# A change to a kernel

A Trainium2 kernel in Tile. Each change is traced through the code before it is run; then its result is given, and at the end why.

## The inputs

The reference program's inputs, by name, type and shape:

~~~text
x: float32 [1, 256, 512]
ctx_2048: float32 [1, 4096, 512]
L0_xattn_wq: float32 [512, 2048]
L0_xattn_wk: float32 [512, 512]
L0_xattn_wv: float32 [512, 512]
L0_xattn_wo: float32 [2048, 512]
L0_xattn_wk_ctx: float32 [512, 512]
L0_xattn_wv_ctx: float32 [512, 512]
L0_xattn_q_norm_w: float32 [128]
L0_xattn_k_norm_w: float32 [128]
L0_attn_W_in: float32 [2320, 512]
L0_attn_conv_w: float32 [1280, 4]
L0_attn_conv_b: float32 [1280]
L0_attn_dt_bias: float32 [16]
L0_attn_A_log: float32 [16]
L0_attn_D: float32 [16]
L0_attn_norm_weight: float32 [1024]
L0_attn_W_out: float32 [512, 1024]
L0_ffn_gate_w: float32 [512, 32]
L0_ffn_wg: float32 [32, 512, 192]
L0_ffn_wu: float32 [32, 512, 192]
L0_ffn_wd: float32 [32, 192, 512]
L0_ffn_sg: float32 [512, 384]
L0_ffn_su: float32 [512, 384]
L0_ffn_sd: float32 [384, 512]
~~~

## The kernel

This version passes the check below. Parts that the changes do not touch are left out, as marked.

~~~python
from contextlib import ExitStack, nullcontext
import numpy as np
import concourse.bass as bass
import concourse.tile as tile
from concourse import mybir
from concourse.ap import dram_disjoint_views
from concourse.masks import make_identity
from concourse._compat import with_exitstack
FP = mybir.dt.float32
U32 = mybir.dt.uint32
I32 = mybir.dt.int32
AF = mybir.ActivationFunctionType
# ... lines 13 to 15 left out
P = 128
L = 256
NT = L // P
DM = 512
KD = DM // P
# ... lines 21 to 40 left out
NE = 32
# ... lines 42 to 46 left out
NP = NE // 2
WGU = KD * 2 * FE
WEX = WGU + DM
NHELD = 6
FIXED = 8
# ... lines 52 to 63 left out
def perceiver_layer(ctx: ExitStack, tc: tile.TileContext, a: dict, out: bass.AP):
    nc = tc.nc
    V, S, G, TE = nc.vector, nc.scalar, nc.gpsimd, nc.tensor
    early = ctx.enter_context(tc.tile_pool(name="early", bufs=1))
    const = ctx.enter_context(tc.tile_pool(name="const", bufs=1))
    nw = const.tile([1, 2, HD], FP, name="nw")
    S.dma_start(nw, a["norm_ws"].unsqueeze(0))
    x_sb = const.tile([P, NT, DM], FP, name="x_sb")
# ... lines 72 to 81 left out
    nc.sync.dma_start(x_sb, a["x"].rearrange("(t p) d -> p t d", p=P))
# ... lines 83 to 86 left out
    V.tensor_reduce(nb, nw, AX.X, ALU.max, apply_absolute_value=True)
# ... lines 88 to 100 left out
    xg = tc.dram_tile((NE * L, DM), FP, name="xg")
    ye = tc.dram_tile((ZROW + P, DM), FP, name="ye")
    ye2 = tc.dram_tile((NE * L + P, DM), FP, name="ye2")
# ... lines 104 to 113 left out
    def layer(ctx, bounded):
# ... lines 115 to 118 left out
        xn = keep.tile([P, NT, DM], FP, name="xn")
# ... lines 120 to 159 left out
        def layernorm(t):
            st = small.tile([P, 6], FP, tag="bn", name="bn")
            V.bn_stats(st, x_sb[:, t, :])
# ... lines 163 to 166 left out
            V.tensor_scalar(xn[:, t, :], x_sb[:, t, :], mv[:, 0:1], rs, ALU.subtract, ALU.mult)
# ... lines 168 to 177 left out
        actx = ctx.enter_context(ExitStack())
# ... lines 179 to 237 left out
        def context_pieces(c):
            ct = ctx_tiles.pop(c)
            v, r, raws, key_transpose, _ = context_tiles(c)
# ... lines 241 to 258 left out
        def fast_weights(sums):
# ... lines 260 to 263 left out
            for n, t in zip(("T1", "T2", "T4"), sums):
# ... lines 265 to 267 left out
        def fast_steps(c, behind=None):
# ... lines 269 to 283 left out
            def row(j):
# ... lines 285 to 287 left out
                part = lambda s: (lambda k: s[:, j, k, :])
# ... lines 289 to 301 left out
                def p6():
                    m["y"] = bank()
                    product(m["y"], part(S2), by(T2))
# ... lines 305 to 308 left out
                def p7():
                    product(m["y"], part(S3), T3, False)
                    V.tensor_tensor(u3, m["y"], u3, ALU.add)
                def p5():
                    m["z"] = bank()
                    product(m["z"], part(S1), by(T1))
# ... lines 315 to 321 left out
                def p3():
                    product(m["z"], part(S4), w22, False)
# ... lines 324 to 329 left out
            first, then = row(1), row(0)
            with tc.issue_after(behind) if behind else nullcontext():
                sums()
            if bounded:
                return first + then
            return first + then[0:2] + [turn(3)] + then[2:3] + [turn(1)] + then[3:] + [turn(2), turn(0)]
# ... lines 336 to 338 left out
        def rope_table(tb, w):
            half = lambda i: slice(i * HALF, (i + 1) * HALF)
# ... lines 341 to 406 left out
        def clear(n):
# ... lines 408 to 410 left out
            zeros(xg[e0 * P:e1 * P, :].rearrange("(e p) d -> p e d", p=P),
                  xn[:, 0:1, :].to_broadcast([P, e1 - e0, DM]))
# ... lines 413 to 424 left out
        heads4 = lambda g: slice(g * REP, (g + 1) * REP)
        def keys_of(s, t):
            return list(range(t + 1)) if s == 0 else list(range(CK // P)) if s == 1 else [1, 3, 2, 0]
        def bounded_attention(beside):
# ... lines 429 to 436 left out
            def scores(s, g, t, n):
                kT, _, r = kv[s]
# ... lines 439 to 457 left out
            def values(s, g, t, n, pr):
                _, v, _ = kv[s]
                keys = keys_of(s, t)
                i, last = keys[n], n == len(keys) - 1
                if n == 0:
                    outs[g, t] = ps_o.tile([P, REP * P], FP, tag="o", name="oT")
                TE.matmul(outs[g, t], v[:, i, g * HD:(g + 1) * HD], pr, start=(n == 0), stop=last)
                if last:
# ... lines 466 to 513 left out
        def general_attention():
            with ExitStack() as gctx:
# ... lines 516 to 529 left out
                for s in range(NC + 1):
# ... lines 531 to 536 left out
                    kT, v, _ = kv[s]
                    st = {k: stp.tile([P, NU], FP, tag=k, name=f"g{k}") for k in ("m", "neg", "l", "corr", "sum")}
                    stats[s] = st
                    for t in range(NT):
                        nk = len(keys_of(s, t))
                        width = nk * P
                        for hp in range(NH // 2):
                            i0 = t * NH + hp * 2
                            cols = slice(i0, i0 + 2)
# ... lines 546 to 550 left out
                            if s == 0:
                                V.tensor_tensor(sc[:, :, width - P:width], sc[:, :, width - P:width],
                                                cmask.unsqueeze(1).to_broadcast([P, 2, P]), ALU.add)
                                V.tensor_reduce(st["m"][:, cols], sc[:, :, :width], AX.X, ALU.max)
                            else:
                                mx = small.tile([P, 2], FP, tag="mx", name="mx")
                                V.tensor_reduce(mx, sc[:, :, :width], AX.X, ALU.max)
                                V.tensor_tensor(st["m"][:, cols], stats[s - 1]["m"][:, cols], mx, ALU.max)
                            V.tensor_scalar(st["neg"][:, cols], st["m"][:, cols], -SCALE, None, ALU.mult)
# ... lines 560 to 564 left out
                            if s > 0:
                                d = small.tile([P, 2], FP, tag="d", name="d")
                                V.tensor_tensor(d, stats[s - 1]["m"][:, cols], st["m"][:, cols], ALU.subtract)
                                S.activation(st["corr"][:, cols], d, AF.Exp, scale=SCALE)
# ... lines 569 to 612 left out
        def mamba_memory():
# ... lines 614 to 618 left out
            off = [krp.tile([P, REP, HD], FP, tag="kn", name="off") for _ in range(2)]
# ... lines 620 to 622 left out
            for t, (tag, shape) in enumerate((("kT", [P, NKV, CK]), ("v", [P, CK // P, NKV * HD]))):
# ... lines 624 to 626 left out
                m.update({(n, t): v for n, v in zip(names, sm)})
# ... lines 628 to 638 left out
        tok = lambda t: slice(t * P, (t + 1) * P)
        def project_out(t):
            def piece(j):
# ... lines 642 to 645 left out
                if j == 3:
                    V.tensor_tensor(x_sb[:, t, :], m["ps_o", t], x_sb[:, t, :], ALU.add)
# ... lines 648 to 728 left out
        def tokens_back(t):
            xc, xt, xdt = m["xc", t], m["xt"][:, t, :], m["xdt"][:, t, :]
            def piece(q):
# ... lines 732 to 734 left out
                cols = slice(q * 512, (q + 1) * 512)
                S.copy(xt[:, cols], tp)
                V.tensor_tensor(heads(xdt[:, cols]), heads(xt[:, cols]),
# ... lines 738 to 750 left out
                m["py", t, j] = py = ps_o.tile([P, REP * P], FP, tag="o", name="ps_yd")
# ... lines 752 to 755 left out
        def state():
# ... lines 757 to 760 left out
            for j in range(2):
                cols = slice(j * 512, (j + 1) * 512)
                G.tensor_tensor(heads(m["xdd"][:, cols]), heads(m["xdt"][:, 0, cols]),
                                m["decay", 0][:, j * 8:j * 8 + 8].unsqueeze(2).to_broadcast([P, 8, SP]), ALU.mult)
                ps = bank("ps_s0")
                TE.matmul(ps, b0, m["xdd"][:, cols], start=True, stop=True)
                S.copy(m["s0"][:, cols], ps)
        def carried(t):
            def piece(j):
                cols = slice(j * 512, (j + 1) * 512)
                po = bank("ps_off")
                TE.matmul(po, m["xc", t][:, XCT - 1, :], m["s0"][:, cols], start=True, stop=True)
# ... lines 773 to 776 left out
        def assemble(t):
            y, zs = m["y", t], m["zs"][:, t, :]
            for j in range(2):
                cols = slice(j * 512, (j + 1) * 512)
                G.tensor_tensor(heads(y[:, cols]), heads(m["xt"][:, t, cols]),
                                d_bc[:, j * 8:j * 8 + 8].unsqueeze(2).to_broadcast([P, 8, SP]), ALU.mult)
                if t > 0:
                    G.tensor_tensor(y[:, cols], y[:, cols], m["off", t, j], ALU.add)
            for j in range(2):
                cols = slice(j * 512, (j + 1) * 512)
                V.tensor_tensor(y[:, cols], m["py", t, j], y[:, cols], ALU.add)
                V.tensor_tensor(y[:, cols], y[:, cols], zs[:, cols], ALU.mult)
# ... lines 789 to 800 left out
        def mamba_out(t):
# ... lines 802 to 804 left out
            V.scalar_tensor_tensor(x_sb[:, t, :], ps, m["ry", t], x_sb[:, t, :], ALU.mult, ALU.add)
            return layernorm(t)
        def routing_memory():
            r = carve(lacc[:, 1], (P,), (P,), (NE,), (NT, NE), (NT, NE), (NT, NE), (NT, NE), (NT, NE), (NT, 8), (NT, 8),
                      (NT, TOPK), (NT, TOPK), (NT,), (NT * TOPK, NE), (FT, L), (1,), (1,), (1,), (1,), (NE,), (NE,), (NE,))
            names = ("iota", "before", "first", "gate", "ev", "mask", "rank", "dst", "m8", "idx", "rowf", "w8", "den", "hot", "act",
                     "p", "free", "key", "pos", "keys", "at", "less")
            m.update(zip(names, r))
            m["hot"] = m["hot"].rearrange("p (t k) e -> p t k e", t=NT)
            G.iota(m["iota"], pattern=[[1, P]], base=0, channel_multiplier=0, allow_small_or_imprecise_dtypes=True)
            V.tensor_scalar(m["first"], m["iota"][:, 0:NE], float(P), None, ALU.mult)
            G.iota(m["p"], pattern=[[0, 1]], base=0, channel_multiplier=1, allow_small_or_imprecise_dtypes=True)
            V.tensor_scalar(m["free"], m["p"], float(FIXED), None, ALU.is_ge)
            V.tensor_tensor(m["before"], upper, ident, ALU.subtract)
# ... lines 819 to 849 left out
        def places():
            mask, first, pos, key, keys, at, less = (m[n] for n in ("mask", "first", "pos", "key", "keys", "at", "less"))
            few, n, low = slice(0, NE), NE - FIXED, slice(FIXED, NE)
# ... lines 853 to 872 left out
            V.tensor_scalar(first[:, low], at[:, low], float(P), float(FIXED * P), ALU.mult, ALU.add)
            V.tensor_scalar(less[:, low], at[:, low], wide, 0.0, ALU.subtract, ALU.max)
            V.scalar_tensor_tensor(first[:, low], less[:, low], -float(HALFP), first[:, low], ALU.mult, ALU.add)
# ... lines 876 to 883 left out
        def result_rows():
# ... lines 885 to 889 left out
            V.tensor_tensor(dst, dst, by_tile(m["first"]), ALU.add)
# ... lines 891 to 895 left out
        def place_rows():
            n, w = NE - FIXED, WIDE - FIXED
            p, half = m["p"], lambda i: slice(i * HALFP, (i + 1) * HALFP)
# ... lines 899 to 923 left out
        def shared_hidden(t):
            def product():
                m["sh_ps"] = [bank("ps_sgu")[:, 0:FSH] for _ in range(2)]
# ... lines 927 to 937 left out
        def shared_down(t):
# ... lines 939 to 941 left out
            V.tensor_tensor(x_sb[:, t, :], ps, x_sb[:, t, :], ALU.add)
        held, rests, weights = [], [], {}
# ... lines 944 to 960 left out
        def load_pair(n, behind=None):
            if n < NP:
# ... lines 963 to 965 left out
        def hold(*tiles, behind=None):
            for tl in tiles:
# ... lines 968 to 993 left out
        chans, silu = zip(*(channels(t) for t in range(NT)))
# ... lines 995 to 1005 left out
        sd, gw = carve(kv[NC][0], (FT, DM), (KD, NE))
        nc.sync.dma_start(sd, a["sd"].rearrange("(j p) n -> p j n", p=P))
        S.dma_start(gw, a["gate_w"].rearrange("(k p) e -> p k e", p=P))
        rests.extend(carve(kv[NC][1], *[(DM,)] * 4) + carve(oacc, (KD * 2 * FSH,), (DM,), (DM,))[1:])
# ... lines 1010 to 1073 left out
        def gather(src, rows, t, *rings):
            got = []
            for k in range(TOPK):
                pool, tag = rings[k % len(rings)]
                yk = pool.tile([P, DM], FP, tag=tag, name="yk")
# ... lines 1079 to 1082 left out
        def add(got, t, ks=range(TOPK)):
            for k in ks:
                yk = got[k]
                V.scalar_tensor_tensor(x_sb[:, t, :], yk, m["w8"][:, t, k:k + 1], x_sb[:, t, :], ALU.mult, ALU.add)
        class Rounds:
            def __init__(self, ctx, weights):
# ... lines 1089 to 1091 left out
                self.ps_x, self.ps_gu = pool("ps_x", 2, space=PSUM), pool("ps_gu", 2, space=PSUM)
# ... lines 1093 to 1101 left out
                return 2 if 2 * n < WIDE else 1
            def fetch(self, n, r0=None):
                if r0 is None and 2 * n < FIXED:
                    r0 = [(2 * n + i) * L for i in range(2)]
                for i in range(self.blocks(n) if r0 is None else 2):
                    to = self.rows[n, i] = self.e4.tile([P, DM], FP, tag="xg", name="xg_sb")
                    if r0 is not None:
                        nc.sync.dma_start(to, xg[r0[i]:r0[i] + P, :])
                    else:
                        first, s = NE - FIXED + (NE - FIXED) // 2, 2 * n - FIXED
                        rows_at(to, xg, first + (s + i if 2 * n < WIDE else WIDE - FIXED + (2 * n - WIDE) // 2))
            def turn(self, n, blocks=None):
                for i in range(blocks or self.blocks(n)):
                    tp = self.ps_x.tile([P, KD, P], FP, tag="x", name="xgTp")
                    src = self.rows.pop((n, i))
                    for k in range(KD):
                        TE.transpose(tp[:, k, :], src[:, k * P:(k + 1) * P], ident)
                    self.xgT[n, i] = self.e4.tile([P, KD, P], FP, tag="xgT", name="xgT")
                    V.tensor_copy(self.xgT[n, i], tp)
            def down_weights(self, n):
                first, second, rest = self.weights[n]
                return first[:, WGU:], second[:, WGU:], rest
            half = staticmethod(lambda i: slice(i * HALFP, (i + 1) * HALFP))
            def gate_up_halves(self, n):
                ps = self.ps_gu.tile([P, 2 * FE], FP, tag="gu", name="ps_egu")
                xT = self.xgT.pop((n, 0))
                w = [self.weights[n][i][:, 0:WGU].rearrange("p (k n) -> p k n", k=KD) for i in range(2)]
                for k in range(KD):
                    for i in range(2):
                        TE.matmul(ps[self.half(i)], xT[:, k, self.half(i)], w[i][:, k, :], start=(k == 0), stop=(k == KD - 1))
                si = self.e2.tile([P, FE], FP, tag="si", name="si")
                S.activation(si, ps[:, 0:FE], AF.Silu)
                hid = self.hid[n] = self.zeroed[n % 2]
                V.tensor_tensor(hid[:, 0:P], si[:, 0:P], ps[:, FE:FE + P], ALU.mult)
                for i in range(2):
                    h = self.half(i)
                    self.done[n] = V.tensor_tensor(hid[h, P + i * REST:P + (i + 1) * REST], si[h, P:FE], ps[h, FE + P:], ALU.mult).ins
            def turn_hidden_halves(self, n):
                tp = self.ps_t.tile([P, 2, P], FP, tag="t", name="hidTp")
                h = self.hid.pop(n)
                for j in range(2):
                    TE.transpose(tp[:, j, :], h[:, j * P:(j + 1) * P], ident)
                self.hidT[n] = self.e2.tile([P, 2, P], FP, tag="hidT", name="hidT")
                S.copy(self.hidT[n], tp)
            def down_halves(self, n, to):
                wd = self.down_weights(n)
                h = self.hidT.pop(n)
                ps = self.ps_ye.tile([P, DM], FP, tag="ye", name="ps_ye")
                for i in range(2):
                    TE.matmul(ps[self.half(i)], h[:, 0, self.half(i)], wd[i], start=True, stop=False)
                TE.matmul(ps, h[:, 1, :], wd[2], start=False, stop=True)
                y = self.e4.tile([P, DM], FP, tag="y", name="y_sb")
                S.copy(y, ps)
                nc.scalar.dma_start(to[self.row0(n):self.row0(n) + P, :], y)
            def spread_halves(self, n, by):
                h = self.hid.pop(n)
                whole = [pool.tile([P, 2, L], FP, tag=tag, name=name) for pool, tag, name in
                         ((self.ps_t, "t", "hid_sp"), (self.ps_ye, "ye", "rest_sp"))]
                for i in range(2):
                    TE.matmul(whole[i][:, 0, :], h[self.half(i), 0:P], by[self.half(i)], start=True, stop=True)
                TE.matmul(whole[1][:, 1, :], h[:, P:2 * P], by, start=True, stop=True)
                hs = self.hidT[n] = self.e2.tile([P, 3, L], FP, tag="hidS", name="hidS")
                S.copy(hs[:, 0, :], whole[0][:, 0, :])
                self.done[n] = V.tensor_copy(hs[:, 1:3, :], whole[1]).ins
            def gate_up(self, n):
                hid = self.hid[n] = self.e2.tile([P, 2 * FE], FP, tag="hid", name="hid")
                for i in range(2):
                    ps = self.ps_gu.tile([P, 2 * FE], FP, tag="gu", name="ps_egu")
                    xT = self.xgT.pop((n, i))
                    w = self.weights[n][i][:, 0:WGU].rearrange("p (k n) -> p k n", k=KD)
                    project(ps, lambda k: xT[:, k, :], lambda k: w[:, k, :])
                    si = self.e2.tile([P, FE], FP, tag="si", name="si")
                    S.activation(si, ps[:, 0:FE], AF.Silu)
                    c0 = 2 * P + i * REST
                    V.tensor_tensor(hid[:, i * P:(i + 1) * P], si[:, 0:P], ps[:, FE:FE + P], ALU.mult)
                    self.done[n] = V.tensor_tensor(hid[:, c0:c0 + REST], si[:, P:FE], ps[:, FE + P:], ALU.mult).ins
            def turn_hidden(self, n):
                tp = self.ps_t.tile([P, 3, P], FP, tag="t", name="hidTp")
                h = self.hid.pop(n)
                for j in range(3):
# ... lines 1182 to 1193 stand in the diff
                h = self.hidT.pop(n)
                ps = [self.ps_ye.tile([P, DM], FP, tag="ye", name="ps_ye") for _ in range(2)]
                for i in range(2):
                    TE.matmul(ps[i], h[:, i, :], wd[i], start=True, stop=False)
                for i in range(2):
                    half = slice(i * REST, (i + 1) * REST)
                    TE.matmul(ps[i], h[half, 2, :], wd[2][half], start=False, stop=True)
                for i in range(2):
                    y = self.e4.tile([P, DM], FP, tag="y", name="y_sb")
                    S.copy(y, ps[i])
                    r0 = self.row0(n) + i * P if rows is None else rows[i]
                    nc.scalar.dma_start(to[r0:r0 + P, :], y)
        with ExitStack() as rctx:
            main = Rounds(rctx, weights)
            yp = rctx.enter_context(tc.tile_pool(name="yp", bufs=3))
            for k in range(KD):
                ps = main.ps_x.tile([P, HEAD * P], FP, tag="x", name="ps_pick")
                for t in range(NT):
                    TE.matmul(ps, xn[:, t, k * P:(k + 1) * P], pick[:, t].rearrange("p e r -> p (e r)"),
                              start=(t == 0), stop=(t == NT - 1))
                (S.copy if k % 2 else V.tensor_copy)(picked[:, k], ps.rearrange("p (e r) -> p e r", r=P))
            for e in range(HEAD):
                main.xgT[e // 2, e % 2] = picked[:, :, e, :]
            idx, rowf, sc, rank, mask, iota = (m[n] for n in ("idx", "rowf", "gate", "rank", "mask", "iota"))
            result_rows()
            spread, = carve(m["kv", 0], (TAIL // 2, L))
            def weights_back():
                V.tensor_tensor(sc, sc, mask, ALU.mult)
                V.tensor_tensor(sc, sc, m["den"].unsqueeze(2).to_broadcast([P, NT, NE]), ALU.mult)
                free = NE - FIXED
                V.tensor_tensor(member, m["at"].unsqueeze(1).to_broadcast([P, TAIL, NE]),
                                iota[:, free - TAIL:free].unsqueeze(2).to_broadcast([P, TAIL, NE]), ALU.is_equal)
                of, of_all = {}, carve(members, *[(TAIL,)] * 4)
                for t in range(NT):
                    for name, v in (("rank", rank), ("sc", sc)):
                        V.tensor_tensor(own, member, v[:, t].unsqueeze(1).to_broadcast([P, TAIL, NE]), ALU.mult)
                        of[name, t] = of_all[len(of)]
                        V.tensor_reduce(of[name, t], own, AX.X, ALU.add)
                for t in range(NT):
                    tp = main.ps_x.tile([P, TAIL // 2, P], FP, tag="x", name="spreadT")
                    for u in range(TAIL // 2):
                        w = pick[:, t, u, :]
                        for i in range(2):
                            s = 2 * u + i
                            V.tensor_scalar(w[:, i * HALFP:(i + 1) * HALFP], iota[:, 0:HALFP], of["rank", t][:, s:s + 1],
                                            of["sc", t][:, s:s + 1], ALU.is_equal, ALU.mult)
                        TE.transpose(tp[:, u, :], w, ident)
                    V.tensor_copy(spread[:, :, t * P:(t + 1) * P], tp)
            FIRST, LAST = HEAD // 2, NP - TAIL // 2
            def spread_last(n):
                main.spread_halves(n, spread[:, n - LAST, :])
            got, r_y, r_x, r_k = None, (main.e4, "y"), (main.e4, "xg"), (yp, "yk")
            for n in range(NP):
                wide = 2 * n < WIDE
                (main.gate_up if wide else main.gate_up_halves)(n)
                if n == LAST + 1:
                    add(got, 0)
                    got = gather(ye, row_y, 1, r_y, r_x, r_y, r_x, r_x, r_k)
                if FIRST <= n + 2 < NP:
                    main.fetch(n + 2)
                if FIRST <= n + 1 < NP and n + 1 > FIRST:
                    main.turn(n + 1)
                if 0 < n <= LAST:
                    (main.down if 2 * (n - 1) < WIDE else main.down_halves)(n - 1, ye)
                    if n + 1 == FIRST:
                        main.turn(n + 1)
                elif n > LAST:
                    if n == LAST + 1:
                        total = [main.ps_ye.tile([P, DM], FP, tag="ye", name="total") for _ in range(NT)]
                    if n == NP - 1:
                        main.down_into(n - 1, total, False, False, [0])
                        with tc.issue_after(main.done[n]):
                            add(got, 1, range(0, TOPK // 2))
# ... lines 1267 to 1273 stand in the diff
                    load_pair(n - 1 + NHELD)
                if n == FIRST + 1:
                    weights_back()
                    some = nc.values_load(crowded, min_val=0, max_val=1)
                if n == LAST:
                    got = gather(ye, row_y, 0, r_k, r_y, r_k, r_x, r_k, r_y)
                if n < LAST:
# ... lines 1281 to 1298 stand in the diff
                    load_weights(main.weights[n], n, True)
                    for h in range(NT):
                        r0 = [(2 * n + i) * L + h * P for i in range(2)]
                        main.fetch(n, r0)
                        main.turn(n, 2)
                        main.gate_up(n)
                        main.turn_hidden(n)
                        main.down(n, ye2, r0)
                row2f, row2 = m["m8"][:, :, 0:TOPK], row_y
                V.tensor_scalar(rowf, rowf, float(NOROOM), float(NE * L), ALU.is_lt, ALU.mult)
                V.tensor_copy(row2f, row)
                V.tensor_tensor(row2f, row2f, rowf, ALU.add)
                V.tensor_scalar(row2f, row2f, float(NE * L), None, ALU.min)
                V.tensor_copy(row2, row2f)
# ... lines 1313 to 1325 stand in the diff
    return {"experts": c(np.concatenate([gu, wd[:, 0:P]], axis=2)), "down_rest": c(wd[:, P:])}
def host_layout(i):
    c = np.ascontiguousarray
    f = {k: np.asarray(v) for k, v in i.items()}
    xa, ma, fa = "L0_xattn_", "L0_attn_", "L0_ffn_"
    d = {
        "x": c(f["x"][0]),
        "ctxT": c(f["ctx_2048"][0].reshape(NC, CK // P, P, KD, P).transpose(0, 4, 1, 3, 2)),
        "rope": rope_tables(),
        "W_inT": c(f[ma + "W_in"].T),
        "W_outT": c(f[ma + "W_out"].T),
        "by_channel": c(np.concatenate([f[ma + "conv_w"].reshape(XCT, P, CONV).transpose(1, 0, 2).reshape(P, XCT * CONV),
                                        f[ma + "conv_b"].reshape(XCT, P).T, f[ma + "norm_weight"].reshape(DIT, P).T],
                                       axis=1)),
        "by_head": c(np.stack([f[ma + k] for k in ("dt_bias", "A_log", "D")])),
        "sgu": c(np.stack([f[fa + "sg"], f[fa + "su"]], axis=1)),
        **expert_weights(f[fa + "wg"], f[fa + "wu"], f[fa + "wd"]),
    }
    d.update({k: c(f[xa + k]) for k in ("wq", "wk", "wv", "wo", "wk_ctx", "wv_ctx")})
    d["norm_ws"] = c(np.stack([f[xa + "q_norm_w"], f[xa + "k_norm_w"]]))
    d.update({k: c(f[fa + k]) for k in ("gate_w", "sd")})
    return d
def kernel(**inputs):
    import concourse.bacc as bacc
    from concourse.bass_utils import run_bass_kernel_spmd
    arrays = {f"in_{k}_dram": v for k, v in host_layout(inputs).items()}
    nc = bacc.Bacc("TRN2", target_bir_lowering=False, num_devices=1)
    aps = {k[3:-5]: nc.dram_tensor(k, v.shape, mybir.dt.from_np(v.dtype), kind="ExternalInput").ap()
           for k, v in arrays.items()}
    out = nc.dram_tensor("out_0_dram", (L, DM), FP, kind="ExternalOutput").ap()
    with tile.TileContext(nc) as tc:
        perceiver_layer(tc, aps, out)
    r = run_bass_kernel_spmd(nc, [arrays], core_ids=[0])
    return r.results[0]["out_0_dram"].reshape(1, L, DM)
~~~

## The check

Each version is built for the chip and then run in the instruction-level simulator with its race detector on. The run must end, and the outputs must be finite and agree with the reference within bounds. A version can fail by a data race, a semaphore race, a deadlock, NaN or inf, wrong values, a read of memory that it has not written, or a refusal by the build. The simulator fills memory that was never written with NaN and refuses most reads of bytes that still belong to an earlier tile. Tile gives a tile its slot at its first write; tiles of one tag take their slots in the order in which the code first writes them, while other ready work may be reordered; a deadlock over slots is found when the kernel is built.

## Change 1, to the kernel above

~~~diff
--- before.py
+++ after.py
@@ -1182,12 +1182,12 @@
                     TE.transpose(tp[:, j, :], h[:, j * P:(j + 1) * P], ident)
                 self.hidT[n] = self.e2.tile([P, 3, P], FP, tag="hidT", name="hidT")
                 S.copy(self.hidT[n], tp)
-            def down_into(self, n, total, first, last, tiles=range(NT)):
+            def down_into(self, n, total, first, last, tiles=range(NT), cols=slice(0, DM)):
                 wd = self.down_weights(n)
                 h = self.hidT[n]
                 for t in tiles:
                     for j in range(3):
-                        TE.matmul(total[t], h[:, j, t * P:(t + 1) * P], wd[j],
+                        TE.matmul(total[t], h[:, j, t * P:(t + 1) * P], wd[j][:, cols],
                                   start=(first and j == 0), stop=(last and j == 2))
             def down(self, n, to, rows=None):
                 wd = self.down_weights(n)
@@ -1267,7 +1267,7 @@
                         spread_last(n)
                         with tc.issue_after(main.done[n]):
                             add(got, 1, range(TOPK // 2, TOPK))
-                        main.down_into(n - 1, total, False, False, [1])
+                        main.down_into(n - 1, total, False, True, [1])
                     else:
                         main.down_into(n - 1, total, n - 1 == LAST, False)
                 if n > 0:
@@ -1281,18 +1281,20 @@
                     (main.turn_hidden if wide else main.turn_hidden_halves)(n)
                 elif n < NP - 1:
                     spread_last(n)
-            main.down_into(NP - 1, total, False, True)
-            def finish(t):
-                V.tensor_tensor(x_sb[:, t, :], total[t], x_sb[:, t, :], ALU.add)
-            def store(t):
-                nc.sync.dma_start(out[t * P:(t + 1) * P, :], x_sb[:, t, :])
-            with tc.If(some == 0) as arms:
-                for t in range(NT):
-                    finish(t)
-                    store(t)
-            with arms.Else():
-                for t in range(NT):
-                    finish(t)
+            halves = [slice(i * DM // 2, (i + 1) * DM // 2) for i in range(2)]
+            parts = [main.ps_x.tile([P, DM // 2], FP, tag="x", name="part") for _ in halves]
+            def finish(t, ps, cols=slice(0, DM)):
+                V.tensor_tensor(x_sb[:, t, cols], ps, x_sb[:, t, cols], ALU.add)
+            def store(t, cols=slice(0, DM)):
+                nc.sync.dma_start(out[t * P:(t + 1) * P, cols], x_sb[:, t, cols])
+            main.down_into(NP - 1, total, False, True, [0])
+            finish(1, total[1])
+            for cols, part in zip(halves, parts):
+                main.down_into(NP - 1, {1: part}, True, True, [1], cols)
+            with tc.If(some == 1) as arms:
+                finish(0, total[0])
+                for cols, part in zip(halves, parts):
+                    finish(1, part, cols)
                 main.weights = {}
                 for n in range(NP):
                     main.weights[n] = (held[2 * (n % 2)], held[2 * (n % 2) + 1], rests[n % 2])
@@ -1313,13 +1315,19 @@
                 for t in range(NT):
                     add(gather(ye2, row2, t, (main.e4, "xg")), t)
                     store(t)
+            with arms.Else():
+                finish(0, total[0])
+                store(0)
+                for cols, part in zip(halves, parts):
+                    finish(1, part, cols)
+                    store(1, cols)
     flag = nc.values_load(small_scores, min_val=0, max_val=1)
-    with tc.If(flag == 1) as arms:
+    with tc.If(flag == 0) as arms:
+        with ExitStack() as lctx:
+            layer(lctx, False)
+    with arms.Else():
         with ExitStack() as lctx:
             layer(lctx, True)
-    with arms.Else():
-        with ExitStack() as lctx:
-            layer(lctx, False)
 def expert_weights(wg, wu, wd):
     c = np.ascontiguousarray
     gu = np.concatenate([wg, wu], axis=2).reshape(NE, KD, P, 2 * FE).transpose(0, 2, 1, 3).reshape(NE, P, WGU)
~~~

### Trace

1. The diff, hunk by hunk.
   - `down_into` gains `cols` and slices the moving operand, `wd[j][:, cols]`.
   - In trip n = NP-1, `down_into(n - 1, total, False, True, [1])` now has `last=True` for tile 1.
   - The tail adds `halves` (columns 0:256 and 256:512) and two PSUM tiles `parts`, from `main.ps_x`, tag "x". `finish` and `store` gain column arguments.
   - `finish(1, total[1])` moves ahead of the branch. Expert pair NP-1, tile 1, goes into `parts` rather than `total[1]`.
   - The inner branch is turned round: `some == 1` (slow path) is now the If arm, and the fast path is the Else arm. Both arms read `total[0]` and both parts.
   - The outer branch is turned round: `flag == 0` runs `layer(lctx, False)` first in the text, and the Else arm runs `layer(lctx, True)`.

2. Are the shapes legal? `spread_halves` makes `hidT[n]` as `[P, 3, L]`, so `h[:, j, 128:256]` is [128, 128]. `down_weights` gives `first[:, WGU:]` and `second[:, WGU:]`, with WEX - WGU = DM = 512 columns. The third weight is a `(DM,)` carve, which `down` also slices as a two-dimensional operand. `wd[j][:, 0:256]` is then [128, 256], and `part` is [128, 256] fp32, 1024 bytes. Each part pads to one bank, so neither matmul crosses a bank. Operands agree.

3. Do the accumulation flags still give the right sums? At n-1 == LAST, `total` starts with `first=True`. Later pairs pass False, so they add. In trip NP-1, tile 1 adds pair NP-2 and stops. `finish(1, total[1])` then adds pairs LAST..NP-2 to `x_sb[:, 1]`. Pair NP-1 goes to the parts with `first=True, last=True`, hence start at j = 0 and stop at j = 2. Each start clears the written bits of its whole bank, as the Trainium skill's PSUM page says. The parts are separate tiles, each with a bank of its own, so neither clear reaches the other part or `total[0]`. Tile 0 receives NP-1 in `total[0]` through `[0]`. No pair is lost or counted twice.

4. Could `finish(1, total[1])` collide with the matmuls of the parts? VectorE reads the bank of `total[1]`, while TensorE writes the banks of the "x" tag. Those are different banks. The wait before the read follows from the tracked write to `total[1]`. The updates of `x_sb[:, 1]` by `add(got, 1, ...)` and by `finish` all name the same tile and run on VectorE with tracked dependencies. No access is unordered here.

5. Do the parts get slots when first written? `pool("ps_x", 2, space=PSUM)` gives the tag "x" two slots. Its earlier users are `ps_pick`, `xgTp` and `spreadT`. The last `xgTp` is written by `main.turn(n + 1)` at n = NP-2 and read by `V.tensor_copy(self.xgT[n, i], tp)`. With that copy done, both slots free, and the two parts take both. From here on the tag "x" has no free slot until a part is released.

6. When is a part released? A tile's release depends on all its accessors. For each part these are the three matmuls, `finish(1, part, cols)` in the If arm, and `finish(1, part, cols)` in the Else arm. The Else arm stands last in the text, so the last accessor is there.

7. What asks for tag "x" before that? The If arm, after its finishes, runs `for n in range(NP)`, and for n = 0, h = 0 it does `main.fetch(n, r0)` and `main.turn(n, 2)`. The loop in `turn` runs i = 0: `tp = self.ps_x.tile([P, KD, P], FP, tag="x", name="xgTp")`, followed by `TE.transpose(tp[:, k, :], ...)`. This is the first write of a new "x" tile, so it needs a slot. Both slots belong to the parts, whose release waits on instructions of the Else arm. An If block is scheduled as a discrete unit: nothing of the Else arm can be brought into it, and the Else arm cannot be scheduled until the If arm is complete. The transpose waits for the release, the release waits for the Else arm, and the Else arm waits for the transpose.

8. Did the old text hold the same cycle? There the fast arm came first and contained only `finish` and `store`, with no new PSUM tile. The Else arm ran `finish(t)` for both tiles, the last accessors of `total`, and only then called `main.turn` and `main.down`. The tag "x" was not held at all. The new `parts` hold that tag across the branch, so the old version's success does not carry over.

9. Is the tag "ye" in the same position? `total[0]` is also read by `finish(0, total[0])` in the later Else arm, and `down` in the slow arm makes two "ye" tiles. `spread_halves` makes a "ye" tile, `rest_sp`, while both totals live, so at least three slots exist. `total[1]` is read for the last time before the branch, and with it released two slots may be free beside `total[0]`. The pool's line with `bufs` for "ye" is left out, but three slots suffice: this tag closes, unlike "x".

10. Could a release be made per arm, so that the If arm's own finish frees the part? The printed code has no call that releases a part early. The release rule counts all accessors, and the later arm's read is one of them. How the builder treats a tile read in both arms beyond this rule is not visible, which is the remaining uncertainty.

11. Is the outer swap harmless? `layer(lctx, False)` is now first, with its own pools opened under `lctx` and closed at the end of the arm. The shared tiles printed, such as `x_sb`, `nw` and `xg`, come from outside with no new tile of their tags made inside the printed layer code. The values of `flag` still map 0 to False and 1 to True. That hunk closes on `with ExitStack() as lctx`.

12. Is the inner condition's meaning kept? `values_load(crowded, min_val=0, max_val=1)` limits `some` to 0 or 1, so `some == 1` selects the old Else work. The stores of the fast arm cover row tile 0 in full and row tile 1 in two disjoint column halves. Values are right if the kernel builds.

13. Weighing. Arithmetic, banks, shapes and branch meaning all close. One fault remains: two slots of tag "x" are held by `parts`, written before the branch and read in both arms, while the If arm's first `main.turn` needs one. It does not depend on input data, since both arms are built. The forecast is a slot deadlock reported at the build, with some doubt left about how releases are treated across the two arms.

Verdict before the run: it deadlocks (chance of passing: 30 in 100).

### Result

The version deadlocked.

~~~text
DeadlockException: Deadlock detected!
Tile xgTp_8426 (needed by I-8427, InstMatmult from kernel.py::1118) is waiting for a slot of tag 'x' of pool 'ps_x' (bufs=2); all of that tag's slots are held by part_8403, part_8404.
Tile xg_sb_8535 (needed by I-8536, InstDMACopy from kernel.py::1109) is waiting for a slot of tag 'xg' of pool 'e4' (bufs=4); all of that tag's slots are held by xg_sb_8422, xg_sb_8424, xg_sb_8477, xg_sb_8479.
If the tiles on a line above must be live at the same time, raise bufs= for their tag or give some of them another tag.
  line 1364, in kernel: with tile.TileContext(nc) as tc:
~~~

## Trying a fix

Steps 5 to 7 found this. `part_8403` and `part_8404` hold both slots of 'x' (bufs=2), and `xgTp_8426` waits in `turn`. The untransposed `xg_sb_8422`, `8424`, `8477` and `8479` then fill 'xg' (bufs=4) against `8535`. Reading the parts before the branch keeps the new arm order.

~~~diff
--- before.py
+++ after.py
@@ -1292,8 +1292,8 @@
             for cols, part in zip(halves, parts):
                 main.down_into(NP - 1, {1: part}, True, True, [1], cols)
+            finish(0, total[0])
+            for cols, part in zip(halves, parts):
+                finish(1, part, cols)
             with tc.If(some == 1) as arms:
-                finish(0, total[0])
-                for cols, part in zip(halves, parts):
-                    finish(1, part, cols)
                 main.weights = {}
                 for n in range(NP):
@@ -1317,8 +1317,6 @@
                     store(t)
             with arms.Else():
-                finish(0, total[0])
                 store(0)
-                for cols, part in zip(halves, parts):
-                    finish(1, part, cols)
+                for cols in halves:
                     store(1, cols)
     flag = nc.values_load(small_scores, min_val=0, max_val=1)
~~~

All readers of the parts and of `total[0]` now stand before the branch, so 'x' and 'ye' have their slots back when the slow arm asks. Once `turn` runs, the 'xg' tiles drain too. Both arms did the same additions, so the sums keep their values and the Else arm only stores. No tile or byte is added. The remaining risk is a second fault in left-out lines, likely around the outer swap, that the deadlock hid. Chance of passing: 88 in 100.

The patched version passed the check.

The run confirms that the patched version builds and passes the check in the simulator; it was not run on a chip. It does not single out the outer swap, which no run tested alone. The patch cures the fault for the check. It gives up making the last additions inside the arms, between the stores of the fast one.

## Why change 1 failed

The rule is that a tile's release depends on all its accessors, and that an If block is scheduled as a discrete unit. A tile read in both arms therefore keeps its slot through the whole first arm. The message confirms who holds the slots. Before the change, the tag "x" was not held at all when the slow arm asked for new PSUM tiles.

On a chip. The build stops while the instructions are being ordered, so no program exists and nothing reaches a chip.

The trace in hindsight. The forecast of a deadlock was right, and by the true cause. Steps 6 and 7 decided it. Step 10's doubt, whether a release might be made per arm, is settled: the parts still held both slots. Step 9 rested on a left-out `bufs` line for "ye"; its inference of at least three slots follows from two totals living beside `rest_sp`. Neither run with the new arm order tests whether the tag closes with `total[0]` still held: the slow arm asks for "ye" only behind the transpose that never got its slot, and the patch reads `total[0]` before the branch. Step 8 rightly says that before the change the tag "x" was not held at all. The trace did not foresee the "xg" line, which is not a separate fault: the patched version leaves that tag as it was and passes. That pass also agrees with steps 3 and 12 on the sums and the stores, for the arms that the check's input took; what is printed does not show which those were.

To carry over. When a tile written before a branch is still used in an arm, whichever arm it is, check whether either arm asks for a new tile of the same tag while such tiles hold all of its slots. Check this again when arms are swapped.
